# A change to a kernel

A Trainium2 kernel in raw Bass. Each change is traced through the code before it is run; then its result is given, and at the end why.

## The inputs

The reference program's inputs, by name, type and shape:

~~~text
x: float32 [32, 128, 256]
ctx_1024: float32 [32, 128, 256]
mask_BxS2_ik0: int32 [32, 128]
g_xattn: float32 [2]
g_ffn: float32 [2]
L0_xattn_W_Q: float32 [256, 256]
L0_xattn_b_Q: float32 [256]
L0_xattn_W_K: float32 [256, 256]
L0_xattn_b_K: float32 [256]
L0_xattn_W_V: float32 [256, 256]
L0_xattn_b_V: float32 [256]
L0_xattn_W_O: float32 [256, 256]
L0_xattn_b_O: float32 [256]
L0_ffn_router_w: float32 [256, 8]
L0_ffn_router_b: float32 [8]
L0_ffn_W1: float32 [8, 256, 1024]
L0_ffn_b1: float32 [8, 1024]
L0_ffn_W2: float32 [8, 1024, 256]
L0_ffn_b2: float32 [8, 256]
L1_xattn_Wq: float32 [256, 256]
L1_xattn_Wk: float32 [256, 256]
L1_xattn_Wv: float32 [256, 256]
L1_ffn_router_w: float32 [8, 256]
L1_ffn_w_gate: float32 [8, 512, 256]
L1_ffn_w_up: float32 [8, 512, 256]
L1_ffn_w_down: float32 [8, 256, 512]
~~~

## The kernel

This version passes the check below. Parts that the changes do not touch are left out, as marked.

~~~python
from contextlib import ExitStack
import numpy as np
import concourse.bass as bass
from concourse import mybir
F32 = mybir.dt.float32
F32R = mybir.dt.float32r
I32 = mybir.dt.int32
U32 = mybir.dt.uint32
ACT = mybir.ActivationFunctionType
ALU = mybir.AluOpType
AX = mybir.AxisListType
B, S, D, NH, DK = 32, 128, 256, 16, 16
T = B * S
E = 8
F0, F1 = 1024, 512
G = 4
NG = B // G
# ... lines 18 to 20 left out
GE, KE = 6, 16
assert KE <= -(-(2 * GE * G * S - E * (TS - 1)) // TS)
# ... lines 23 to 67 left out
        assert self.keys[self.n] == key, (self.sem.name, key, self.keys[self.n])
        self.n += 1
        return self.sem, self.step
class Chain:
    def __init__(self, sem):
        self.sem, self.n = sem, 0
    def up(self):
        self.n += 1
        return self.sem, 1
    @property
    def now(self):
        return self.sem, self.n
class Once:
    def __init__(self, eng):
        self.eng, self.been = eng, {}
    def wait_ge(self, sem, n):
        if n > self.been.get(sem.name, 0):
            self.eng.wait_ge(sem, n)
            self.been[sem.name] = n
FIRST, START, LAST = -8, 128, 180
LIST0, W0, TX, LIST1 = 116, 124, (125, 126), 171
class Part:
    def __init__(self, g, lo, hi):
        self.g, self.lo, self.hi, self.n, self.key = g, lo, hi, hi - lo, (g, lo)
        self.js, self.bs = slice(lo, hi), slice(g * G + lo, g * G + hi)
        if g < NG - 2:
            e = 16 * g + 4 * hi + 9
            self.start, self.root, self.x, self.tok = e, e, (e + 2, e + 3), e + 4
            self.lt, self.alt, self.axr = (e + 4, e + 5), (e + 4, e + 5), e + 5
            self.lg, self.vlg, self.max, self.index, self.sel, self.gates = e + 6, e + 7, e + 7, e + 8, e + 8, e + 9
            self.rk, self.exp, self.gates2, self.vrk, self.rank, self.rows = e + 9, e + 9, e + 10, e + 10, e + 10, e + 11
            self.scatter = [e + 12 + n // 2 for n in range(8)]
        else:
            at = START + (0 if g < NG - 1 else 15)
            self.start, self.root = (at, at + 1) if g == NG - 1 else (START - 7, START - 7)
            self.x, self.tok = (at + (4 if g == NG - 1 else 2), at + (5 if g == NG - 1 else 3)), at + 7
            self.lt, self.alt, self.axr = (at + 11, at + 14), (at + 12, at + 15), at + 16
            self.lg, self.vlg, self.max, self.index, self.sel, self.gates = at + 17, at + 18, at + 19, at + 20, at + 21, at + 22
            self.rk, self.exp, self.gates2, self.vrk, self.rank, self.rows = at + 23, at + 23, at + 24, at + 24, at + 25, at + 26
            self.scatter = [at + 27 + n for n in range(8)]
PARTS = [Part(g, 0, G) for g in range(NG)]
NU = 4 * B
X0, Q0, K0, V0 = (6, 7), (8, 9), (0, 1), (10, 11)
def grp(s, k):
    g, m = divmod(s - k + 16, 16)
    return g if m == 0 and 0 < g < NG else None
def key_queue(L, b):
    return 2 if (L, b) == (1, 0) else b % 2
def bat(s, k):
    b, m = divmod(s - k, 4)
    return b if m == 0 and 0 <= b < B else None
AT = {"ot": 8, "a_ot": 8, "v_ot": 9, "op": 10, "xup": 11, "stats": 12}
LATE_AT = {"ot": {30: 0, 31: 5}, "a_ot": {30: 1, 31: 6}, "v_ot": {30: 2, 31: 7}, "op": {30: 4, 31: 9}, "xup": {30: 6, 31: 10},
           "stats": {28: 4, 29: 5, 30: 8, 31: 13}}
def step(s, name):
    for b in range(B):
        if s == (START + LATE_AT[name][b] if b in LATE_AT[name] else 4 * b + AT[name]):
            return b
    return None
def late(i, k):
    s = START + 4 * i + k
    return s if s < LAST else None
def program(nc, A):
    ctx = ExitStack()
    with ctx:
        def sb(name, shape, dt=F32):
            return ctx.enter_context(nc.sbuf_tensor(name, shape, dt))
        def mark(name, keys, step=1):
            return Mark(ctx.enter_context(nc.semaphore(name)), keys, step)
        def chain(name):
            return Chain(ctx.enter_context(nc.semaphore(name)))
        xs_d = [nc.dram_tensor(n, (E * REG, m), F32, kind="Internal").ap() for n, m in zip(("xs_scr", "xs1_scr"), ROWS)]
        ys_d = [nc.dram_tensor("ys_scr", (2 * T, D), F32, kind="Internal").ap(), A["out"].rearrange("b s d -> (b s) d")]
        cst = sb("cst", [128, NC_])
        X = sb("X", [128, B, D])
        KXR = sb("KXR", [128, 2 * 4096], F32R)
        PTR = sb("PTR", [128, 4096], F32R)
# ... lines 145 to 203 left out
        CT = PTR[:, 2048:4096].rearrange("p (z t n) -> p z t n", z=2, t=2)
# ... lines 205 to 211 left out
        CX = U2[:, 2048:4096].rearrange("p (r t n) -> p r t n", r=2, t=2)
# ... lines 213 to 226 left out
        def xr(g):
            return XR if g < NG - 1 else XR2
# ... lines 229 to 236 left out
        LL = range(2)
        units = [(L, i) for L in LL for i in range(NU)]
        bats = [(L, b) for L in LL for b in range(B)]
        gt2 = [(L, g, t) for L in LL for g in range(NG) for t in range(2)]
        grps = [(L, g) for L in LL for g in range(NG)]
# ... lines 242 to 248 left out
        d_bq, d_cst, d_small = mark("d_bq", [0], 16), mark("d_cst", [0], 16), mark("d_small", range(5), 16)
        d_x = [mark(f"d_x{g}", [g], 16) for g in range(NG)]
        d_ctx = [mark(f"d_ctx{r}", [k for k in grps if k[1] % 2 == r], 16) for r in range(2)]
        d_mi = mark("d_mi", range(NG), 16)
        d_k = [mark(f"d_k{r}", [(L, b, h) for L, b in bats if key_queue(L, b) == r for h in range(8)], 16) for r in range(3)]
        d_yl = [mark(f"d_yl{r}", [b for b in range(B) if b % 3 == r], 16) for r in range(3)]
        d_out = mark("d_out", range(NG), 16)
        d_sc = [mark(f"d_sc{r}", [(L,) + p.key + (z, j) for L in LL for p in PARTS if p.g % 2 == r for z in range(2) for j in range(p.lo, p.hi)], 16) for r in range(2)]
        d_fw = [mark(f"d_fw{n}", tiles, 16) for n in range(4)]
        d_b1 = [mark(f"d_b1{r}", [i for i in range(NT) if i % 2 == r], 16) for r in range(2)]
        d_fx = [mark(f"d_fx{r}", [k for k in tiles if k[1] % 2 == r], 16) for r in range(2)]
        d_b2 = [mark(f"d_b2{r}", [i for i in range(NT) if i % 2 == r], 16) for r in range(2)]
        d_fy = [mark(f"d_fy{r}", [k for k in tile2 if k[1] % 2 == r], 16) for r in range(2)]
        d_pad = [mark(f"d_pad{x}", LL, 16) for x in range(E)]
        d_w2 = mark("d_w2", range(3), 16)
        s_th, s_bq, s_ir, s_va = (mark(n, [0]) for n in ("s_th", "s_bq", "s_ir", "s_va"))
        s_kz = mark("s_kz", [(L, r) for L in LL for r in range(2)])
        s_wq = mark("s_wq", LL)
        WORDER = ((1, 0, 2, 3), (1, 0, 2))
        s_wh = mark("s_wh", [(L, i) for L in LL for i in WORDER[L]])
        s_wl = mark("s_wl", [(L, i) for L in LL for i in WORDER[L]])
        s_bo, s_bomm, s_bov = (mark(n, [0]) for n in ("s_bo", "s_bomm", "s_bov"))
        m_s, m_t, m_av = (mark(n, units) for n in ("m_s", "m_t", "m_av"))
        m_xt, m_q, m_k, m_v = (mark(n, gt2) for n in ("m_xt", "m_q", "m_k", "m_v"))
        m_o, a_o = mark("m_o", bats), mark("a_o", bats)
        m_ot, m_op = mark("m_ot", range(B)), mark("m_op", range(B))
        m_lt, m_lg, m_rk = mark("m_lt", prt2), mark("m_lg", prts), mark("m_rk", prts)
        v_mx, a_p, a_pt = (mark(n, units) for n in ("v_mx", "a_p", "a_pt"))
        a_xt, v_xt, a_q, v_q, a_k, v_k, a_v = (mark(n, gt2) for n in ("a_xt", "v_xt", "a_q", "v_q", "a_k", "v_k", "a_v"))
        a_ct, v_st1 = (mark(n, grps) for n in ("a_ct", "v_st1"))
        p_ct, v_ct = mark("p_ct", [k for k in grps if k[1]]), mark("v_ct", [(0, 0), (1, 0)])
        v_ln1 = mark("v_ln1", grps)
        p_rs1 = mark("p_rs1", [k for k in grps if k != (1, 0)])
        p_rs2 = mark("p_rs2", prts)
        p_mf, v_mk = mark("p_mf", range(NG)), mark("v_mk", range(NG))
        v_on, v_xup = mark("v_on", bats), mark("v_xup", bats)
        p_xb, a_ot, v_ot = (mark(n, range(B)) for n in ("p_xb", "a_ot", "v_ot"))
        v_yl = mark("v_yl", range(B))
        v_rs2, a_xr, p_tok, v_lg, v_sel, v_ga1, a_gx, v_ga, v_rk, v_pi = (
            mark(n, prts) for n in ("v_rs2", "a_xr", "p_tok", "v_lg", "v_sel", "v_ga1", "a_gx", "v_ga", "v_rk", "v_pi"))
        v_xr = mark("v_xr", prts)
        a_lt = mark("a_lt", prt2)
        v_pd, v_tl0, v_tl = mark("v_pd", LL), mark("v_tl0", LL), mark("v_tl", LL)
        m_x, a_x, v_x, v_xi = (mark(n, tiles) for n in ("m_x", "a_x", "v_x", "v_xi"))
        m_h, a_h, a_hh, v_h = mark("m_h", hid), mark("a_h", hid), mark("a_hh", hid), mark("v_h", hid)
        v_hm = mark("v_hm", [k[1:] for k in hid if k[0] == 1])
        m_dn, v_y = mark("m_dn", tile2), mark("v_y", [k for k in tile2 if k[0] == 0])
        a_y = mark("a_y", [k for k in tile2 if k[0] == 1])
        m_y = (v_y, a_y)
        a_w = [mark(f"a_w{n}", tiles) for n in range(4)]
        v_w1, v_w2, p_w0 = (mark(n, tiles) for n in ("v_w1", "v_w2", "p_w0"))
        p_w3 = mark("p_w3", [k for k in tiles if k[0] == 0 or k[1] >= KE])
        v_w3 = mark("v_w3", [(1, i) for i in range(KE)])
        def l_w(L, i, n):
            return v_w3 if n == 3 and L == 1 and i < KE else (p_w0, v_w1, v_w2, p_w3)[n]
        v_c, p_c = chain("v_c"), chain("p_c")
        def w_cols(L, wb, n):
            nf, o2 = NFs[L], (2 * F0, 4 * F1)[L]
            if n < 2:
                fw = (F0, F1)[L] // 2
                return wb[:, 0:o2].rearrange("p (q f) -> p q f", q=o2 // (2 * fw))[:, :, n * fw:(n + 1) * fw]
# ... lines 310 to 315 left out
        def uses_bk(L):
# ... lines 317 to 324 left out
            for i in range(1, NT):
                if i + 1 < NT:
                    out.append((("tx", i + 1), v_x[L, i + 1]))
                for k in range(4):
                    if (s := late(i, k)) is not None:
                        uses_step(L, s, out)
            return out
        def uses_step(L, s, out):
                for name, at, empty in (("xt", X0, v_xt), ("q", Q0, v_q), ("k", K0, v_k), ("v", V0, a_v)):
                    for n in range(2):
                        if (g := grp(s, at[n])) is not None:
# ... lines 336 to 338 left out
                if L == 0 and (b := step(s, "ot")) is not None:
                    out.append((("ot", b), v_ot[b]))
                if L == 0 and (b := step(s, "op")) is not None:
                    out.append((("op", b), v_xup[0, b]))
                for p in PARTS:
# ... lines 344 to 348 left out
                    if s == p.rk:
                        out.append((("rk", p.key), v_rk[(L,) + p.key]))
        before, place = {}, {}
        for L in LL:
            uses, nb = uses_bk(L), 2
            for (_, empty), (use, _) in zip(uses, uses[nb:]):
                before[(L,) + use] = empty
            for n, (use, _) in enumerate(uses):
                place[(L,) + use] = (BK, BO_)[n % nb]
            for n in range(2):
                place[L, "k", 0, n] = place[L, "q", 0, n] = (BK, BO_)[n]
                place[L, "v", 0, n] = SB_[n]
                place[L, "xt", 0, n] = (SB_[2], PTB[0])[n]
        pt_place, pt_before, turns = {}, {}, []
        for s in range(FIRST, LAST):
            if 0 <= s < NU:
                turns.append((("p", s), a_pt, s))
            if (b := bat(s, 6)) is not None:
                turns.append((("o", b), v_on, b))
        for n, (use, _, _) in enumerate(turns):
            pt_place[use] = PTB[n % 2]
            if n >= 2:
                pt_before[use] = turns[n - 2][1:]
        def turn_free(w, L, *use):
            if use in pt_before:
                empty, n = pt_before[use]
                w.wait_ge(*empty[L, n])
        def bank_free(w, *use):
            if use in before:
                w.wait_ge(*before[use])
        def ct_low(L, g):
            return (p_ct if g else v_ct)[L, g]
        def experts_out(w, L):
            w.wait_ge(*m_dn[L, NT - 1, 1])
            w.wait_ge(*m_y[L][L, NT - 1, 1])
            w.wait_ge(*v_h[L, NT - 1, 3])
            w.wait_ge(*p_w3[L, NT - 1])
            w.wait_ge(*d_fy[(NT - 1) % 2][L, NT - 1, 1])
            w.wait_ge(*d_fy[NT % 2][L, NT - 2, 1])
        def three(e, o, left, right, first, done):
            (wh, wl), (xh, xl) = left, right
            e.matmul(o, wh, xh, start=first, stop=False)
            e.matmul(o, wh, xl, start=False, stop=False)
            return e.matmul(o, wl, xh, start=False, stop=done)
        def pe_proj(e, L, bank, wi, src, m):
            ms = slice(m * 128, m * 128 + 128)
            for t in range(2):
                ins = three(e, bank[:, :], (WR[:, wi, 0, t, ms], WR[:, wi, 1, t, ms]), (src[:, 0, t], src[:, 1, t]), t == 0, t == 1)
            return ins
        def pe_turn(e, w, L, g, t):
            w.wait_ge(*v_ln1[L, g])
            w.wait_ge(*d_cst[0])
            bank = place[L, "xt", g, t]
            for j in range(G):
                ins = e.transpose(bank[:, j * 128:(j + 1) * 128], XN[:, j, t * 128:(t + 1) * 128], ident)
            ins.then_inc(*m_xt(L, g, t))
        def pe_query(e, w, L, g, m):
            w.wait_ge(*s_wl[L, 0])
            w.wait_ge(*v_xt[L, g, 1])
            pe_proj(e, L, place[L, "q", g, m], 0, XT, m).then_inc(*m_q(L, g, m))
        def pe_key(e, w, L, g, m):
            w.wait_ge(*s_wl[L, 1])
            w.wait_ge(*ct_low(L, g))
            pe_proj(e, L, place[L, "k", g, m], 1, CT, m).then_inc(*m_k(L, g, m))
        def pe_value(e, w, L, g, h):
            w.wait_ge(*s_wl[L, 2])
            for j in range(2):
                bs = slice((2 * h + j) * 128, (2 * h + j + 1) * 128)
                for t in range(2):
                    ins = three(e, place[L, "v", g, h][:, j * 256:(j + 1) * 256], (CT[:, 0, t, bs], CT[:, 1, t, bs]),
# ... lines 419 to 451 left out
        def pe_step(e, w, L, s):
# ... lines 453 to 477 left out
            if (b := bat(s, 6)) is not None:
# ... lines 479 to 484 left out
            for name, at, project in (("xt", X0, pe_turn), ("q", Q0, pe_query), ("k", K0, pe_key), ("v", V0, pe_value)):
                for n in range(2):
                    if (g := grp(s, at[n])) is not None:
# ... lines 488 to 495 left out
            if L == 0 and (b := step(s, "ot")) is not None:
# ... lines 497 to 501 left out
            if L == 0 and (b := step(s, "op")) is not None:
# ... lines 503 to 508 left out
            for p in PARTS:
# ... lines 510 to 525 left out
                if s == p.rk:
                    w.wait_ge(*v_sel[k])
                    bank_free(w, L, "rk", p.key)
                    sv = SEL[:, p.js].rearrange("p g e -> p (g e)")
                    e.matmul(place[L, "rk", p.key][:, 0:p.n * E], cst[:, C_UT:C_UT + 128], sv, start=True, stop=True)
                    e.matmul(place[L, "rk", p.key][:, 32:32 + p.n * E], cst[:, C_ONE:C_ONE + 128], sv, start=True, stop=True).then_inc(*m_rk(*k))
# ... lines 532 to 586 left out
        def pe_late(e, w, L, i, k):
            if (s := late(i, k)) is not None:
# ... lines 589 to 609 left out
        def act_context(e, w, L, g):
# ... lines 611 to 613 left out
            e.activation(CT[:, 0], CX[:, g % 2], ACT.Copy).then_inc(*a_ct(L, g))
# ... lines 615 to 682 left out
        def act_step(e, w, L, s):
            if (b := bat(s, OC)) is not None:
# ... lines 685 to 702 left out
            if (g := grp(s, -2)) is not None:
                act_context(e, w, L, g)
            for at, take in ((X0, act_turn), (Q0, act_query), (K0, act_key), (V0, act_value)):
                for n in range(2):
                    if (g := grp(s, at[n])) is not None:
                        take(e, w, L, g, n)
            if L == 0 and (b := step(s, "a_ot")) is not None:
# ... lines 710 to 713 left out
            for p in PARTS:
# ... lines 715 to 722 left out
                if s == p.axr:
                    w.wait_ge(*v_xr[k])
                    if p.lo == 0 and 0 < g < NG - 1:
                        w.wait_ge(*d_sc[(g - 1) % 2][L, g - 1, 0, 1, G - 1])
                    e.activation(xr(g)[:, 1, js, 0:D], xr(g)[:, 0, js, 0:D], ACT.Copy).then_inc(*a_xr(*k))
                if s == p.exp:
# ... lines 729 to 744 left out
        def pad(e, w, L, x):
            w.wait_ge(*v_pd[L])
            v = e.value_load(pdi[0:1, x:x + 1], min_val=0, max_val=E * REG - TS)
            e.dma_start(xs_d[L][bass.ds(v, TS), :].rearrange("(a p) d -> p a d", a=2),
                        cst[:, C_PAD:C_PAD + ROWS[L]][:, None, :].to_broadcast([128, 2, ROWS[L]])).then_inc(*d_pad[x](L))
# ... lines 750 to 793 left out
        def act_late(e, w, L, i, k):
            if (s := late(i, k)) is not None:
# ... lines 796 to 868 left out
        def dve_turn(e, w, L, g, t):
            w.wait_ge(*a_xt[L, g, t])
            e.tensor_tensor(XT[:, 1, t], place[L, "xt", g, t][:, :], XT[:, 0, t].bitcast(F32), ALU.subtract).then_inc(*v_xt(L, g, t))
        def dve_query(e, w, L, g, m):
            w.wait_ge(*a_q[L, g, m])
            hi, lo, bank = QR[:, g % 2, 0, m].bitcast(F32), QR[:, g % 2, 1, m], place[L, "q", g, m]
            if L == 0:
                ins = e.scalar_tensor_tensor(lo, bank[:, :], bqk[:, 0, m:m + 1], hi, ALU.add, ALU.subtract)
            else:
                ins = e.tensor_tensor(lo, bank[:, :], hi, ALU.subtract)
            ins.then_inc(*v_q(L, g, m))
        def dve_key(e, w, L, g, m):
# ... lines 881 to 883 left out
            if L == 0:
                ins = e.scalar_tensor_tensor(lo, bank4, bqk[:, 1, m:m + 1], hi, ALU.add, ALU.subtract)
            else:
                ins = e.tensor_tensor(lo, bank4, hi, ALU.subtract)
            ins.then_inc(*v_k(L, g, m))
        def dve_rests(e, w, L, s):
            for at, rest in ((X0, dve_turn), (Q0, dve_query), (K0, dve_key)):
                for n in range(2):
                    if (g := grp(s, at[n])) is not None:
                        rest(e, w, L, g, n)
        def dve_small(e, w, L, s):
            if L == 0 and (b := step(s, "v_ot")) is not None:
                w.wait_ge(*a_ot[b])
                oh, ol = (OT[:, b % 2, z].rearrange("p t n -> p (t n)") for z in range(2))
                e.tensor_tensor(ol, place[0, "ot", b][:, 0:256], oh.bitcast(F32), ALU.subtract).then_inc(*v_ot(b))
            if L == 0 and (b := step(s, "xup")) is not None:
# ... lines 900 to 902 left out
            for p in PARTS:
# ... lines 904 to 912 left out
                if s == p.vrk:
# ... lines 914 to 916 left out
                    e.tensor_copy(RK[:, :, 0:p.n], place[L, "rk", p.key][:, 0:64].rearrange("p (z g e) -> p z g e", z=2, g=G)[:, :, 0:p.n]).then_inc(*v_rk(*k))
# ... lines 918 to 937 left out
        def dve_gates(e, w, L, p):
            k, js, n = (L,) + p.key, p.js, p.n
            if L == 0:
                e.tensor_tensor(rt[:, 0, js, 0], m8[:, js, 1], m8[:, js, 0], ALU.subtract).then_inc(*v_ga1(*k))
# ... lines 942 to 946 left out
            for z in range(2):
                vb = m8[:, js, z:z + 1].to_broadcast([128, n, E])
                a, f = rt[:, 1 + 3 * z, js], rt[:, 2 + 3 * z, js]
                e.tensor_tensor(a, LG[:, js], vb, ALU.subtract).then_inc(*v_c.up())
# ... lines 951 to 1005 left out
        def dve_weight(e, w, L, i):
            w.wait_ge(*s_wh[L, i])
            e.tensor_tensor(WR[:, i, 1], WS[:, i], WR[:, i, 0].bitcast(F32), ALU.subtract).then_inc(*s_wl(L, i))
# ... lines 1009 to 1011 left out
        def dve_add_rows(e, w, b):
            w.wait_ge(*d_yl[b % 3][b])
            e.scalar_tensor_tensor(X[:, b], YL[:, b % 3, 0], GT[:, 0, b:b + 1], X[:, b], ALU.mult, ALU.add).then_inc(*v_c.up())
            w.wait_ge(*v_c.now)
            e.scalar_tensor_tensor(X[:, b], YL[:, b % 3, 1], GT[:, 1, b:b + 1], X[:, b], ALU.mult, ALU.add).then_inc(*v_yl(b))
        def dve_stats(e, w, L, b):
            g, j = b // G, b % G
            w.wait_ge(*(v_yl[b] if L else d_x[g][g]))
            e.bn_stats(st6[:, 0, j], X[:, b]).then_inc(*v_c.up())
            w.wait_ge(*v_c.now)
            if g:
                w.wait_ge(*v_ln1[L, g - 1])
            e.bn_aggr(mv[:, 0, j], st6[:, 0, j]).then_inc(*v_c.up())
        def dve_norm(e, w, L, g, n):
            if (L, g) == (1, 0):
                w.wait_ge(*v_c.now)
            else:
                w.wait_ge(*p_rs1[L, g])
            if g:
                w.wait_ge(*m_xt[L, g - 1, 1])
            for j in (2 * n, 2 * n + 1):
                ins = e.tensor_scalar(XN[:, j], X[:, g * G + j], mv[:, 0, j, 0:1], rs[:, 0, 1, j:j + 1], ALU.subtract, ALU.mult)
            if n:
                ins.then_inc(*v_ln1(L, g))
        def dve_mask(e, w, g):
            w.wait_ge(*p_mf[g])
            if g >= 2:
                w.wait_ge(*m_s[1, 16 * (g - 1) - 1])
            ca = cst[:, None, C_CAUS:C_CAUS + 128].to_broadcast([128, G, 128])
            e.tensor_tensor(MK[:, g % 2], MF, ca, ALU.add).then_inc(*v_mk(g))
        def dve_context(e, w, L):
            w.wait_ge(*a_ct[L, 0])
            e.tensor_tensor(CT[:, 1], CX[:, 0], CT[:, 0].bitcast(F32), ALU.subtract).then_inc(*v_ct(L, 0))
        def dve_first(e, w, L):
            if L == 0:
                dve_weight(e, w, 0, 1)
                dve_context(e, w, 0)
                dve_scale_query_weight(e, w, 0)
                for b in range(G):
                    dve_stats(e, w, 0, b)
                dve_rsqrt_start(e, w, 0, slice(0, G)).then_inc(*v_st1(0, 0))
                w.wait_ge(*d_bq[0])
                e.tensor_scalar(bqk[:, 0, :], bqk[:, 0, :], -0.25, None, ALU.mult).then_inc(*s_bq(0))
                dve_weight(e, w, 0, 0)
                dve_weight(e, w, 0, 2)
                for m in range(2):
                    dve_key(e, w, 0, 0, m)
            else:
                dve_context(e, w, 1)
                for m in range(2):
                    dve_key(e, w, 1, 0, m)
                dve_mask(e, w, 0)
                for b in range(G):
                    dve_add_rows(e, w, b)
                    dve_stats(e, w, 1, b)
                dve_rsqrt_start(e, w, 0, slice(0, G)).then_inc(*v_st1(1, 0))
                w.wait_ge(*v_st1[1, 0])
                dve_rsqrt(e, w, 0, slice(0, G))
            for n in range(2):
                dve_norm(e, w, L, 0, n)
            for n in range(2):
                dve_turn(e, w, L, 0, n)
            for m in range(2):
                dve_query(e, w, L, 0, m)
            if L == 0:
                dve_weight(e, w, 0, 3)
                w.wait_ge(*d_cst[0])
                e.tensor_scalar(IR[:, :], ident, NEG_L, None, ALU.mult).then_inc(*s_ir(0))
            e.memset(CR[:, 0], 0.0).then_inc(*v_c.up())
        def dve_step(e, w, L, s):
            if 0 <= s + 3 < NU:
                i = s + 3
                w.wait_ge(*m_s[L, i])
                if i >= 4:
                    w.wait_ge(*a_p[L, i - 4])
                e.tensor_reduce(mx[:, i % 4], SB_[i % 3][:, :].rearrange("p (h k) -> p h k", h=4), AX.X, ALU.min).then_inc(*v_mx(L, i))
            if (b := bat(s, 7)) is not None:
                w.wait_ge(*m_o[L, b])
                o = pt_place["o", b][:, :].rearrange("p (h d) -> p h d", d=32)
                e.reciprocal(rec[:, b % 2], o[:, :, 16]).then_inc(*v_c.up())
                w.wait_ge(*v_c.now)
                if L == 0 and b >= 2:
                    w.wait_ge(*m_ot[b - 2])
                if L == 0 and b == 0:
                    w.wait_ge(*s_bomm[0])
                e.tensor_tensor(ON[:, b % 2].rearrange("p (h d) -> p h d", h=NH), o[:, :, 0:16],
                                rec[:, b % 2, :, None].to_broadcast([128, NH, 16]), ALU.mult).then_inc(*v_on(L, b))
                if L == 1:
                    w.wait_ge(*v_on[1, b])
                    e.scalar_tensor_tensor(X[:, b], ON[:, b % 2], th[:, 1:2], X[:, b], ALU.mult, ALU.add).then_inc(*v_xup(1, b))
            dve_rests(e, w, L, s - 1)
            dve_small(e, w, L, s)
            for j in range(G):
                if L == 1 and (g := grp(s, -3 + j)) is not None:
                    dve_add_rows(e, w, g * G + j)
            for j in range(G):
                if (g := grp(s, -2 + j)) is not None:
                    dve_stats(e, w, L, g * G + j)
            if (g := grp(s, 2)) is not None:
                dve_rsqrt_start(e, w, 0, slice(0, G)).then_inc(*v_st1(L, g))
            for n in range(2):
                if (g := grp(s, 4 + n)) is not None:
                    dve_norm(e, w, L, g, n)
            if L == 1 and (g := grp(s, 6)) is not None:
                dve_mask(e, w, g)
            if L == 0 and s == 1:
                w.wait_ge(*d_small[4])
                e.tensor_copy(ON[:, 0].rearrange("p (t n) -> p t n", t=2), bqk[:, 2, :, None].to_broadcast([128, 2, 128])).then_inc(*s_bo(0))
            if L == 0 and s == 2:
                w.wait_ge(*s_bomm[0])
                e.tensor_tensor(bo[:, :], bo[:, :], place[0, "bo", 0][:, 0:D], ALU.add).then_inc(*v_c.up())
                w.wait_ge(*v_c.now)
                w.wait_ge(*s_th[0])
                e.tensor_scalar(bo[:, :], bo[:, :], th[:, 0:1], None, ALU.mult).then_inc(*s_bov(0))
            for p in PARTS:
                k = (L,) + p.key
                if s == p.start:
                    dve_rsqrt_start(e, w, 1, p.js).then_inc(*v_rs2(*k))
                if s in p.x:
                    w.wait_ge(*p_rs2[k])
                    if p.g == NG - 1 and p.lo == 0:
                        w.wait_ge(*p_ct[L, NG - 1])
                        w.wait_ge(*a_ct[L, NG - 1])
                    elif p.lo == 0 and p.g:
                        w.wait_ge(*d_sc[(p.g - 1) % 2][L, p.g - 1, 0, 1, G - 1])
                        w.wait_ge(*m_lt[L, p.g - 1, 0, 1])
                    mid = (p.lo + p.hi) // 2
                    for j in (range(p.lo, mid), range(mid, p.hi))[s - p.x[0]]:
                        ins = e.tensor_scalar(xr(p.g)[:, 0, j, 0:D], X[:, p.g * G + j], mv[:, 1, j, 0:1], rs[:, 1, 1, j:j + 1], ALU.subtract, ALU.mult)
                    if s == p.x[1]:
                        ins.then_inc(*v_xr(*k))
                if s == p.max:
                    dve_max(e, w, L, p)
                if s == p.index:
                    dve_index(e, w, L, p)
                if s == p.sel:
                    dve_sel(e, w, L, p)
                if s == p.gates:
                    dve_gates(e, w, L, p)
                if s == p.gates2:
                    dve_gates2(e, w, L, p)
                if s == p.rank:
                    dve_rank(e, w, L, p)
                if s == p.rows:
                    dve_rows(e, w, L, p)
            for n in range(4):
                if s == LIST0 + n:
                    dve_lists_early(e, w, L, n)
            for n in range(3):
                if s == LIST1 + n:
                    dve_lists(e, w, L, n)
            if (b := step(s, "stats")) is not None:
# ... lines 1164 to 1178 left out
        def dve_lists_early(e, w, L, n):
            c, ti = CR[:, GE * G], cst[:, C_TILE:C_TILE + KE]
# ... lines 1181 to 1199 left out
            elif n == 2:
# ... lines 1201 to 1205 left out
                e.tensor_tensor(ta[:, 1, 1:E], ta[:, 0, 1:E], ta[:, 0, 0:E - 1], ALU.subtract).then_inc(*v_c.up())
                w.wait_ge(*v_c.now)
                e.tensor_reduce(tv[:, 2, 0:KE], ge, AX.X, ALU.add).then_inc(*v_c.up())
                e.tensor_tensor(ta[:, 2, 0:E - 1], ta[:, 1, 1:E], ta[:, 1, 0:E - 1], ALU.subtract).then_inc(*v_c.up())
# ... lines 1210 to 1216 left out
        def dve_lists(e, w, L, part):
            n, lt, ti = CR[:, B], cst[:, C_LT:C_LT + 64].rearrange("p (a b) -> p a b", a=E), cst[:, C_TILE:C_TILE + NT - KE]
            if part == 0:
# ... lines 1220 to 1228 left out
                e.tensor_tensor(tl[:, 0], tl[:, 2], ta[:, 1], ALU.subtract).then_inc(*v_c.up())
# ... lines 1230 to 1257 left out
        def low_w(e, w, L, i, n):
# ... lines 1259 to 1262 left out
            e.tensor_tensor(w_cols(L, WL, n), w_raw(L, n), hi, ALU.subtract).then_inc(*l_w(L, i, n)(L, i))
        def dve_turn_x(e, w, L, i):
            w.wait_ge(*a_x[L, i])
            e.tensor_tensor(XS[i % 2][:, 1], place[L, "tx", i][:, :], XS[i % 2][:, 0].bitcast(F32), ALU.subtract).then_inc(*v_x(L, i))
# ... lines 1267 to 1288 left out
        def dve_hidden(e, w, L, i, q):
            w.wait_ge(*a_hh[L, i, q])
            if L == 0:
                high, low = (hs(i, z, 2 * q, 2 * q + 2) for z in range(2))
                ins = e.tensor_tensor(low, HB[:, i % 2, 2 * q:2 * q + 2], high.bitcast(F32), ALU.subtract)
            else:
                high, low = (hs(i, z, q, q + 1)[:, 0] for z in range(2))
                ins = e.tensor_tensor(low, HBK[q][:, 256:512], high.bitcast(F32), ALU.subtract)
# ... lines 1297 to 1301 left out
        def dve_late(e, w, L, i, k):
            if (s := late(i, k)) is not None:
# ... lines 1304 to 1334 left out
                if i:
                    dve_late(e, w, L, i, 3)
            if L == 0:
                dve_y(e, w, NT - 2)
                for i in WORDER[1]:
                    dve_weight(e, w, 1, i)
                dve_y(e, w, NT - 1)
        def pool_context(e, w, L, g):
            w.wait_ge(*a_ct[L, g])
            e.tensor_tensor(CT[:, 1], CX[:, g % 2], CT[:, 0].bitcast(F32), ALU.subtract).then_inc(*p_ct(L, g))
        def pool_rsqrt(e, w, L, g):
            w.wait_ge(*v_st1[L, g])
            rsqrt_steps(e, w, p_c, 0, slice(0, G), (0, 1, 2)).then_inc(*p_rs1(L, g))
        def pool_mask(e, w, g):
            w.wait_ge(*d_mi[g])
            if g:
                w.wait_ge(*v_mk[g - 1])
            e.tensor_scalar(MF, MI, -NEG_R, NEG_R, ALU.mult, ALU.add).then_inc(*p_mf(g))
        def pool_first(e, w, L):
            if L == 1:
                w.wait_ge(*m_dn[0, NT - 1, 1])
                pool_mask(e, w, 0)
            e.memset(KXF[:, 0], 0.0).then_inc(*s_kz(L, 0))
            if L == 0:
                e.memset(VA[:, :, :, :], 1.0).then_inc(*s_va(0))
            e.memset(KXF[:, 1], 0.0).then_inc(*s_kz(L, 1))
            if L == 0:
                pool_rsqrt(e, w, 0, 0)
                w.wait_ge(*d_cst[0])
        def pool_step(e, w, L, s):
            if (g := grp(s, -2)) is not None:
                pool_context(e, w, L, g)
            if (g := grp(s, 2)) is not None:
                pool_rsqrt(e, w, L, g)
            if L == 1 and (g := grp(s, 5)) is not None:
                pool_mask(e, w, g)
            if L == 0 and (b := bat(s, 6)) is not None:
                w.wait_ge(*s_bov[0])
                w.wait_ge(*v_ln1[0, b // G])
                e.tensor_tensor(X[:, b], X[:, b], bo[:, :], ALU.add).then_inc(*p_xb(b))
            for p in PARTS:
                k, g = (L,) + p.key, p.g
                if s == p.root:
                    w.wait_ge(*v_rs2[k])
                    rsqrt_steps(e, w, p_c, 1, p.js, (0, 1, 2)).then_inc(*p_rs2(*k))
                if s == p.tok:
                    if g < NG - 1:
                        w.wait_ge(*v_xr[k])
                    for z in range(2):
                        k0 = C_TOK + (0, z)[L == 0] * B
                        tok = cst[:, k0 + p.bs.start:k0 + p.bs.stop]
                        ins = e.tensor_scalar(xr(g)[:, z, p.js, D:D + 1].rearrange("p g o -> p (g o)"), tok, 1.0, None, ALU.mult)
                    ins.then_inc(*p_tok(*k))
                for n, (z, j) in enumerate((z, j) for z in range(2) for j in range(p.lo, p.hi)):
                    if s == p.scatter[n]:
                        w.wait_ge(*v_pi[k])
                        w.wait_ge(*a_xr[k])
                        w.wait_ge(*p_tok[k])
                        e.indirect_dma_start(xs_d[L], bass.IndirectOffsetOnAxis(ap=PI[:, g % 2, z, j:j + 1], axis=0),
                                             xr(g)[:, z, j, 0:ROWS[L]], None).then_inc(*d_sc[g % 2](L, g, p.lo, z, j))
        def pool_attention(e, w, L):
# ... lines 1396 to 1400 left out
        def pool_late(e, w, L, i, k):
            if (s := late(i, k)) is not None:
                pool_step(e, w, L, s)
        def pool_y(e, w, L, i):
# ... lines 1405 to 1408 left out
            elif L == 1:
                w.wait_ge(*d_out[NG - 1])
# ... lines 1411 to 1428 left out
                for k in (2, 3):
                    pool_late(e, w, L, i, k)
            low_w(e, w, L, NT - 1, 3)
            for i in (NT - 2, NT - 1):
                pool_y(e, w, L, i)
        def sp_expert(e, w, L, i):
            w.wait_ge(*(v_tl[L] if i >= KE else v_tl0[L]))
            return e.value_load(tvi[0:1, 0, i:i + 1], min_val=0, max_val=E - 1)
        def sp_fetch(e, w, L, i, n, v):
            if i:
                w.wait_ge(*l_w(L, i - 1, n)[L, i - 1])
            src = A[("wpack0", "wpack1")[L]][bass.ds(v, 1)].rearrange("e p n -> p (e n)")
            e.dma_start(w_raw(L, n), w_cols(L, src, n)).then_inc(*d_fw[n](L, i))
        def sp_fetch_b1(e, w, i, v):
            if i >= 2:
                w.wait_ge(*a_h[0, i - 2, 3])
            e.dma_start(b1s[:, i % 2], A["wpack0"][bass.ds(v, 1)].rearrange("e p n -> p (e n)")[:, 2 * F0 + 8 * D:W0N]).then_inc(*d_b1[i % 2](i))
        def sp_fetch_x(e, w, L, i):
            r = i % 2
            w.wait_ge(*(v_tl[L] if i >= KE else v_tl0[L]))
            if i == 0:
                for g in (GE - 2, GE - 1):
                    w.wait_ge(*d_sc[g % 2][L, g, 0, 1, G - 1])
                if L == 1:
                    w.wait_ge(*v_yl[B - 1])
            if i >= 2:
                w.wait_ge(*m_x[L, i - 2])
                w.wait_ge(*v_xi[L, i - 2])
            if i == KE:
                for x in range(E):
                    w.wait_ge(*d_pad[x][L])
                for g in (NG - 2, NG - 1):
                    w.wait_ge(*d_sc[g % 2][L, g, 0, 1, G - 1])
            v = e.value_load(tvi[0:1, 1, i:i + 1], min_val=0, max_val=E * REG - TS)
            e.dma_start(xt[:, r, :, 0:ROWS[L]], xs_d[L][bass.ds(v, TS), :].rearrange("(a p) d -> p a d", a=2)).then_inc(*d_fx[r](L, i))
        def sp_fetch_b2(e, w, i, v):
            if i >= 2:
                w.wait_ge(*v_y[0, i - 2, 1])
            else:
                w.wait_ge(*m_xt[0, NG - 1, 1])
            e.dma_start(b2s[:, i % 2], A["L0_ffn_b2"][bass.ds(v, 1)].rearrange("e n -> (e n)").partition_broadcast(128)).then_inc(*d_b2[i % 2](i))
        def sp_load_x(e, g):
            e.dma_start(X[:, g * G:(g + 1) * G, :], xin[:, g * G:(g + 1) * G, :]).then_inc(*d_x[g](g))
        def sp_context(e, w, L, g):
            if g >= 2:
                w.wait_ge(*ct_low(L, g - 2))
            e.dma_start(CX[:, g % 2], A["ctx_t"].rearrange("(t p) n -> p t n", p=128)[:, :, g * 512:(g + 1) * 512]).then_inc(*d_ctx[g % 2](L, g))
        def sp_mask(e, w, g):
            if g:
                w.wait_ge(*p_mf[g - 1])
            e.dma_start(MI[:, :, :], A["mask_BxS2_ik0"][g * G:(g + 1) * G, :].rearrange("b s -> (b s)").partition_broadcast(128)
                        .rearrange("p (b s) -> p b s", b=G)).then_inc(*d_mi(g))
        def sp_rows(e, w, b):
            if b >= 3:
                w.wait_ge(*v_yl[b - 3])
            e.dma_start(YL[:, b % 3], ys_d[0].rearrange("(k b p) d -> p b k d", k=2, p=128)[:, b]).then_inc(*d_yl[b % 3](b))
        def sp_first(e, w, L):
            if L == 0:
                e.dma_start(WS[:, 1], A["w_qkvo"][:, 1]).then_inc(*d_ws[1](0))
                sp_context(e, w, 0, 0)
# ... lines 1489 to 1499 left out
                sp_load_x(e, 1)
                sp_context(e, w, 0, 1)
                for b in range(2):
                    keys(e, w, 0, b)
            else:
                w.wait_ge(*v_h[0, NT - 1, 3])
                sp_mask(e, w, 0)
                experts_out(w, 0)
                for b in range(4):
                    sp_rows(e, w, b)
                keys(e, w, 1, 1)
        def sp_ahead(e, n):
            name = ("Wq", "Wk", "Wv")[n]
            e.dma_start(WS[:, n], A["L1_xattn_" + name].rearrange("(t p) n -> p t n", p=128)).then_inc(*d_w2(n))
        def sp_store_x(e, w, g):
            w.wait_ge(*v_xup[1, (g + 1) * G - 1])
            e.dma_start(oview[:, g * G:(g + 1) * G, :], X[:, g * G:(g + 1) * G, :]).then_inc(*d_out(g))
        def sp_attention(e, w, L):
            sp_first(e, w, L)
            for s in range(FIRST, START):
                if (g := grp(s, -4)) is not None:
                    if g != 1:
                        sp_context(e, w, L, g)
                    if L == 1:
                        sp_mask(e, w, g)
                if L == 0 and (g := grp(s, -8)) is not None and g != 1:
                    sp_load_x(e, g)
                if L == 1:
                    for j in range(G):
                        if (g := grp(s, -6 + j)) is not None:
                            sp_rows(e, w, g * G + j)
                    if s >= 26 and (s - 26) % 16 == 0:
                        sp_store_x(e, w, (s - 26) // 16)
                if (b := bat(s, -8)) is not None and b >= 2:
                    keys(e, w, L, b)
                if s == 121:
                    for b in (B - 2, B - 1):
                        w.wait_ge(*d_k[key_queue(L, b)][L, b, 7])
                    v = sp_expert(e, w, L, 0)
                    for n in range(4):
                        sp_fetch(e, w, L, 0, n, v)
                    for i in range(2):
                        sp_fetch_x(e, w, L, i)
        def sp_experts(e, w, L):
            if L == 0:
                sp_fetch_b1(e, w, 0, sp_expert(e, w, 0, 0))
            v = sp_expert(e, w, L, 1)
            for n in range(2):
                sp_fetch(e, w, L, 1, n, v)
            sp_fetch_x(e, w, L, 2)
            for i in range(NT):
                x, m = 4 * (i - KE + 5), i - KE - 2
                if L == 1 and i == 1:
                    sp_store_x(e, w, NG - 1)
                if i + 1 < NT and L == 0:
                    sp_fetch_b1(e, w, i + 1, sp_expert(e, w, 0, i + 1))
                if L == 0:
                    sp_fetch_b2(e, w, i, sp_expert(e, w, L, i))
                if i:
                    sp_fetch(e, w, L, i, 3, sp_expert(e, w, L, i))
                if x in (0, 4):
                    pad(e, w, L, x)
                if i + 3 < NT:
                    sp_fetch_x(e, w, L, i + 3)
                if x in (0, 4):
                    pad(e, w, L, x + 1)
                if L == 0 and 0 <= m < 3:
                    sp_ahead(e, m)
                if L == 0 and 3 <= m < 5:
                    sp_context(e, w, 1, m - 3)
                if i + 2 < NT:
                    v = sp_expert(e, w, L, i + 2)
                    for n in range(2):
                        sp_fetch(e, w, L, i + 2, n, v)
                if x in (0, 4):
                    pad(e, w, L, x + 2)
                if i + 1 < NT:
                    sp_fetch(e, w, L, i + 1, 2, sp_expert(e, w, L, i + 1))
                if x in (0, 4):
                    pad(e, w, L, x + 3)
        block = ctx.enter_context(nc.Block())
        @block.sync
        def _(e):
            w = Once(e)
            for L in LL:
                sp_attention(e, w, L)
                sp_experts(e, w, L)
            experts_out(w, 1)
            w.wait_ge(*d_out[NG - 1])
        @block.gpsimd
        def _(e):
            w = Once(e)
            for L in LL:
                pool_attention(e, w, L)
                pool_experts(e, w, L)
        @block.scalar
        def _(e):
            w = Once(e)
            for L in LL:
                act_attention(e, w, L)
                act_experts(e, w, L)
        @block.vector
        def _(e):
            w = Once(e)
            for L in LL:
                dve_attention(e, w, L)
                dve_experts(e, w, L)
        @block.tensor
        def _(e):
            w = Once(e)
# ... lines 1610 to 1612 left out
def kernel(**inputs):
# ... lines 1614 to 1618 left out
    def rows(w):
# ... lines 1620 to 1623 left out
    data = {
# ... lines 1625 to 1629 left out
        "wpack0": _np.concatenate([rows(i["L0_ffn_W1"]), rows(i["L0_ffn_W2"]),
                                   i["L0_ffn_b1"].reshape(E, 8, 128).transpose(0, 2, 1)], axis=2),
        "wpack1": _np.concatenate([rows(flip(i["L1_ffn_w_gate"])), rows(flip(i["L1_ffn_w_up"])),
                                   rows(flip(i["L1_ffn_w_down"]))], axis=2),
# ... lines 1634 to 1647 left out
~~~

## The check

Each version is built for the chip and then run in the instruction-level simulator with its race detector on. The run must end, and the outputs must be finite and agree with the reference within bounds. A version can fail by a data race, a semaphore race, a deadlock, NaN or inf, wrong values, a read of memory that it has not written, or a refusal by the build. The simulator fills memory that was never written with NaN and refuses most reads of bytes that still belong to an earlier tile. The race detector takes semaphore waits and drains, with what follows from them, as order. Queue order serves between TensorE's matmuls and transposes, except in the row-tile case below; on another engine it does not order a compute instruction's write after an earlier compute instruction's read, whatever the distance. It also counts as data races, when nothing orders them, two engines on one PSUM bank and 32-partition quadrant, reads included; two matmuls from different row tiles of one tiling mode into one bank and quadrant; and two Pool instructions in which different Q7 cores both read or both write the same 16 partitions, the cores being counted from each operand's start partition. A wait on an engine's compute instruction covers its earlier compute instructions. Most reads of SBUF or PSUM bytes last written under another tensor's name are refused, padding included.

## Change 1, to the kernel above

~~~diff
--- before.py
+++ after.py
@@ -1455,8 +1455,6 @@
                 w.wait_ge(*m_x[L, i - 2])
                 w.wait_ge(*v_xi[L, i - 2])
             if i == KE:
-                for x in range(E):
-                    w.wait_ge(*d_pad[x][L])
                 for g in (NG - 2, NG - 1):
                     w.wait_ge(*d_sc[g % 2][L, g, 0, 1, G - 1])
             v = e.value_load(tvi[0:1, 1, i:i + 1], min_val=0, max_val=E * REG - TS)
@@ -1557,12 +1555,8 @@
                     sp_fetch_b2(e, w, i, sp_expert(e, w, L, i))
                 if i:
                     sp_fetch(e, w, L, i, 3, sp_expert(e, w, L, i))
-                if x in (0, 4):
-                    pad(e, w, L, x)
                 if i + 3 < NT:
                     sp_fetch_x(e, w, L, i + 3)
-                if x in (0, 4):
-                    pad(e, w, L, x + 1)
                 if L == 0 and 0 <= m < 3:
                     sp_ahead(e, m)
                 if L == 0 and 3 <= m < 5:
@@ -1571,12 +1565,8 @@
                     v = sp_expert(e, w, L, i + 2)
                     for n in range(2):
                         sp_fetch(e, w, L, i + 2, n, v)
-                if x in (0, 4):
-                    pad(e, w, L, x + 2)
                 if i + 1 < NT:
                     sp_fetch(e, w, L, i + 1, 2, sp_expert(e, w, L, i + 1))
-                if x in (0, 4):
-                    pad(e, w, L, x + 3)
         block = ctx.enter_context(nc.Block())
         @block.sync
         def _(e):
~~~

### Trace

1. Hunks, in order.
   - `sp_fetch_x`: at `i == KE` the eight waits on `d_pad[x][L]` go. The `d_sc` waits for groups 6 and 7 stay.
   - `sp_experts`, second hunk: `pad(e, w, L, x)` and `pad(e, w, L, x + 1)` go.
   - `sp_experts`, third hunk: `pad(..., x + 2)` and `pad(..., x + 3)` go.
   - Objects touched: DRAM `xs_scr` and `xs1_scr` (`xs_d[L]`), the semaphores `d_pad0..7`, and the reads of `pdi` and of `cst[:, C_PAD:...]`.

2. Which pads ran before? `x = 4 * (i - KE + 5)` with KE = 16. At i = 10, x = -4 and nothing ran. At i = 11, x = 0 gave regions 0, 1, 2, 3. At i = 12, x = 4 gave regions 4 to 7. At i = 13, x = 8 and nothing ran. That is eight pads per layer, sixteen in all. Each `d_pad[x]` has the keys `LL`, one per layer, and the SP loop used both. A second issuer in an unprinted ACT line would have run past the key list, so no pad call remains.

3. Does any wait now hang? The only printed wait on `d_pad` was the one in `sp_fetch_x`, and it goes together with its increments. A wait left on a Mark key that nobody increments would block; no printed line has one. `experts_out` waits on `m_dn`, `m_y`, `v_h`, `p_w3` and `d_fy` only. This closes for the printed code.

4. Does the removal lose other orders? `pad` held SP for `v_pd[L]`, the DVE's completion of `pdi`. The fetches take their offsets from `tvi` after `w.wait_ge(*(v_tl[L] if i >= KE else v_tl0[L]))`, and that stays. The scatters of groups 6 and 7 are still awaited on `d_sc` at i = 16. The scatters of groups 4 and 5 are awaited at i = 0, and each parity's semaphore covers its earlier keys. No new unordered pair of accesses shows.

5. Who writes `xs_d[L]` now? Only `e.indirect_dma_start(xs_d[L], ... PI[:, g % 2, z, j:j + 1] ...)`. Per layer that is 8 groups × 2 × 4 = 64 scatters of 128 rows, or 8192 rows. The tensor has `E * REG` rows, is of kind Internal, and each layer has its own one, so layer 1 inherits nothing from layer 0.

6. What is read? `xs_d[L][bass.ds(v, TS), :]` viewed as `(a p) d` with a = 2 and p filling 128 partitions gives TS = 256. The KE assertion agrees: 2·6·4·128 = 6144, less 8·255 = 2040, is 4104, whose ceiling over 256 is 17, at least 16. That bound also explains tiles 0 to 15: they count only full tiles, of rows from groups 0 to 5, and need no pad.

7. Are tiles from 16 on full? `value_load` takes one start row and the DMA always reads 256 rows. An expert whose count is, for example, 1000 has three full tiles and a fourth with 232 written rows. The other 24 rows were written by the pad that began at that region's own offset `pdi[x]` and covered 256 rows. Routing counts on data are multiples of 256 in all eight regions only by accident.

8. Might the stale rows be ones a scatter wrote anyway? Regions are REG rows apart and rows inside one are ranked from its base, so rows past the count receive no scatter. The list lines are partly left out, but the pad's offset bound `E * REG - TS` and its 256-row length show that the tail was exactly what it supplied. Those rows now hold the simulator's fill, NaN.

9. Does the NaN stay harmless? The fetch puts the row into `xt`, column D (the token number) included. The tile is transposed to place `tx`, then `dve_turn_x` computes `XS[i % 2][:, 1] = place - XS[i % 2][:, 0]`, where NaN minus NaN is NaN. The hidden matmuls and `dve_hidden` carry it on. The token column, consumed under `v_xi`, is NaN as well, so the output row index is no longer the pad's chosen one. Whether a bounds check drops that row is in unprinted lines, but the arithmetic on NaN comes first.

10. Could the category be another one? The origin is DRAM bytes never written, which the plain DMA copies; the visible effect is NaN in `xt`, `XS` and the hidden tiles. The fill value makes this a NaN met on the way rather than a refused stale-tile read, though a refusal at the fetch is the close second. Finite wrong values are unlikely with a NaN fill.

11. Forecast: no hang and no new race appear. The first partial tile of layer 0, at i = 16 or soon after, brings NaN rows into the expert computation, on practically every routing.

Verdict before the run: it produces NaN or inf (chance of passing: 4 in 100).

### Result

The version produced NaN or inf.

~~~text
NonfiniteError: xs_scr has 27756 nan elements, 42.1875%
~~~

## Trying a fix

Steps 7 and 8 found this: removing `pad` left tail rows unwritten. In `xs_scr`, 27756 NaN elements at 42.1875% imply 65792 elements, 256 rows of 257, so 108 rows were unwritten. Filling each layer's scratch before its scatters supplies them while the expert loop stays free of pads.

~~~diff
--- before.py
+++ after.py
@@ -744,8 +744,10 @@
                         act_turn_x(e, w, L, i)
         def pad(e, w, L, x):
-            w.wait_ge(*v_pd[L])
-            v = e.value_load(pdi[0:1, x:x + 1], min_val=0, max_val=E * REG - TS)
-            e.dma_start(xs_d[L][bass.ds(v, TS), :].rearrange("(a p) d -> p a d", a=2),
-                        cst[:, C_PAD:C_PAD + ROWS[L]][:, None, :].to_broadcast([128, 2, ROWS[L]])).then_inc(*d_pad[x](L))
+            w.wait_ge(*d_cst[0])
+            fill = xs_d[L].rearrange("(a p) d -> p a d", p=128)
+            na = E * REG // 128
+            lo, hi = x * na // E, (x + 1) * na // E
+            e.dma_start(fill[:, lo:hi],
+                        cst[:, C_PAD:C_PAD + ROWS[L]][:, None, :].to_broadcast([128, hi - lo, ROWS[L]])).then_inc(*d_pad[x](L))
         def act_w(e, w, L, i, n):
             w.wait_ge(*d_fw[n][L, i])
@@ -1388,4 +1390,6 @@
                 for n, (z, j) in enumerate((z, j) for z in range(2) for j in range(p.lo, p.hi)):
                     if s == p.scatter[n]:
+                        for x in range(E):
+                            w.wait_ge(*d_pad[x][L])
                         w.wait_ge(*v_pi[k])
                         w.wait_ge(*a_xr[k])
@@ -1515,4 +1519,6 @@
         def sp_attention(e, w, L):
             sp_first(e, w, L)
+            for x in range(E):
+                pad(e, w, L, x)
             for s in range(FIRST, START):
                 if (g := grp(s, -4)) is not None:
~~~

Eight static fills cover every scratch row. Pool waits for all of them before scattering, and the fetch's `d_sc` waits carry that order to SP, so tails hold pad rows without a race. Layer 1's increments follow layer 0's waits through `experts_out`. The risks are the left-out value of `REG`, whose product with `E` must divide by 128, a build limit on larger DMAs, and the likely complete load of `cst` under `d_cst`. A pass is more likely than not. Chance of passing: 77 in 100.

The patched version passed the check.

The pass confirms that filled tails remove the NaN and that the order through `d_sc` satisfies the race detector; the patched version was not run on a chip. The patch cures the fault and keeps the expert loop free of pads. It gives up the pads of 256 rows each: the whole scratch is written, and Pool's scatters wait for all eight fills. `REG` and the load of `cst` rested on left-out lines.

## Why change 1 failed

In this check a fixed-length load needs every row that it reads written first, whatever the routing counts, since memory never written holds NaN. Before the change the pads supplied the tails, and the `d_pad[x][L]` waits at `i == KE` ordered them before the fetch. A chip would read whatever the HBM held; stale token numbers in column D could likely direct a result onto a real row. The consuming lines are left out.

The trace in hindsight. The forecast of NaN was right; the run stopped there, so it does not show whether a hang or a race would have followed. Step 7 decided it: a 256-row read over fewer scattered rows, with the pad gone. Step 10 is false in "the visible effect is NaN in `xt`, `XS` and the hidden tiles": the message names `xs_scr`, so the report comes at the read of the source, and the arithmetic of step 9 was not reached. Step 11 is too late in the same way where it has the NaN rows brought into the expert computation: the run was stopped at the fetch. The example of 24 missing rows was only an illustration. The result settles step 10's doubt between NaN and a refused read. Steps 6 and 8 rested on left-out list and rank lines, and step 9's use of the token column was a guess. Step 8 also says too much in "the tail was exactly what it supplied": each pad wrote 256 rows, more than the tail of any partial tile, and where `pdi` put them rests on left-out lines.

To carry over. When a change deletes writes that fill a scratch tensor, compare the rows that the remaining writes cover with the rows that each later load reads, since rows never written reach the load as NaN in this simulator.
